# A change to a kernel

A Trainium2 kernel in raw Bass. Each change is traced through the code before it is run; then its result is given, and at the end why.

## The inputs

From the reference program:

~~~python
kernel_name = 'mk_adj_ffn_d1_adj_r2_368e29'
~~~

The reference program's inputs, by name, type and shape:

~~~text
x: float32 [2048, 256]
adj: int32 [2048, 2048]
L0_gnn_W_self: float32 [256, 256]
L0_gnn_b_self: float32 [256]
L0_gnn_W_nb: float32 [256, 256]
L0_gnn_b_nb: float32 [256]
L0_gnn_W_comb: float32 [512, 256]
L0_gnn_b_comb: float32 [256]
L0_ffn_gate_w: float32 [256, 8]
L0_ffn_gate_b: float32 [8]
L0_ffn_w1: float32 [8, 256, 1024]
L0_ffn_b1: float32 [8, 1024]
L0_ffn_w2: float32 [8, 1024, 256]
L0_ffn_b2: float32 [8, 256]
~~~

## The kernel

This version passes the check below. Parts that the changes do not touch are left out, as marked.

~~~python
from contextlib import ExitStack
import concourse.bass as bass
from concourse import mybir
F32 = mybir.dt.float32
F16 = mybir.dt.float16
BF16 = mybir.dt.bfloat16
I32 = mybir.dt.int32
U32 = mybir.dt.uint32
ALU = mybir.AluOpType
ACT = mybir.ActivationFunctionType
AX = mybir.AxisListType.X
RADD = bass.bass_isa.ReduceOp.add
AT = bass.IndirectOffsetOnAxis
P = 128
EPS = 1e-5
TOP_EXP = 15
def wait(eng, sem, value):
    if isinstance(value, int) and value <= 0:
        return
    eng.wait_ge(sem, value)
def gnn_moe_kernel(nc, x, adj, w_self, b_self, w_nb, b_nb, w_comb, b_comb,
                   gate_w, gate_b, w1, b1, w2, b2, out):
    N, D = x.shape
    E, _, I = w1.shape
    KD = D // P
    KI = I // P
    NT = N // P
    HJ = NT // 2
    SLOT_TILES = (2 * N + E * (P - 1)) // P
    BLOCKS = N // P
    ROW = D + 2
    assert NT == 2 * E and BLOCKS * E == P and KD == 2
    hrows = nc.dram_tensor("hrows", [N, ROW], F32, kind="Internal").ap()
    idtab = nc.dram_tensor("idtab", [P, P], I32, kind="Internal").ap()
    idtab_flat = idtab.rearrange("b (s a) -> (b s) a", a=1)
    with ExitStack() as ctx:
        def sb(name, shape, dt):
            return ctx.enter_context(nc.sbuf_tensor(name, shape, dt))
        def psum(name, shape, dt):
            return ctx.enter_context(nc.psum_tensor(name, shape, dt))
        def sem(name):
            return ctx.enter_context(nc.semaphore(name))
# ... lines 43 to 45 left out
        XH = sb("XH", [P, NT, D + 2], F16)
        XL = sb("XL", [P, NT, D], F16)
# ... lines 48 to 59 left out
        NB = E * KI + 2 * KD
# ... lines 61 to 69 left out
        ident_f = sb("ident_f", [P, P], F32)
        ident_b = sb("ident_b", [P, P], BF16)
        ident_h = sb("ident_h", [P, P], F16)
        before = sb("before", [P, P], BF16)
# ... lines 74 to 89 left out
        h32 = sb("h32", [P, D], F32)
        hT = sb("hT", [P, KD, P], F32)
        hrow = sb("hrow", [P, 2, ROW], F32)
# ... lines 93 to 110 left out
        ediff = sb("ediff", [P, 1], F32)
        eplus = sb("eplus", [P, 1], F32)
        gate0 = sb("gate0", [P, 1], F32)
# ... lines 114 to 147 left out
        tcol = sb("tcol", [P, 3], F32)
        blk_i = sb("blk_i", [P, 1], I32)
        expert_blk = sb("expert_blk", [P, E], F32)
        ids = sb("ids", [P, P], I32)
        tok_i = sb("tok_i", [P, 2, P], I32)
        tok_f = sb("tok_f", [P, 3, P], F32)
        beyond = sb("beyond", [P, P], F32)
        tile_src = sb("tile_src", [P, SLOT_TILES], I32)
        tile_dst = sb("tile_dst", [P, SLOT_TILES], I32)
        ids_now = sb("ids_now", [P, 2, 2], I32)
        src_now = sb("src_now", [P, 2], I32)
        dst_now = sb("dst_now", [P, 2], I32)
        tile_choice = sb("tile_choice", [P, SLOT_TILES], F32)
        tile_expert = sb("tile_expert", [1, SLOT_TILES], I32)
# ... lines 162 to 174 left out
        bank = [psum(f"bank{i}", [P, 512], F32) for i in range(8)]
# ... lines 176 to 212 left out
        s_hst = [sem(f"s_hst{u}") for u in range(2)]
        s_idst = [sem(f"s_idst{u}") for u in range(2)]
# ... lines 215 to 228 left out
        s_h = sem("s_h")
# ... lines 230 to 234 left out
        s_gate = sem("s_gate")
        s_shift = sem("s_shift")
        s_pexp = sem("s_pexp")
        s_vdiff = sem("s_vdiff")
        s_ediff = sem("s_ediff")
        s_meta = sem("s_meta")
        s_chosen = sem("s_chosen")
        s_rank = sem("s_rank")
        s_dest = sem("s_dest")
        s_hlo = sem("s_hlo")
        s_hhi = sem("s_hhi")
        s_sq = sem("s_sq")
        s_fro = sem("s_fro")
        s_scl = sem("s_scl")
        s_frc = sem("s_frc")
        s_scale = sem("s_scale")
        s_whi = sem("s_whi")
        s_wlo = sem("s_wlo")
        s_cnt = sem("s_cnt")
        s_tab = sem("s_tab")
        s_blk = sem("s_blk")
        s_ids = sem("s_ids")
        s_tokf = sem("s_tokf")
        s_tabT = sem("s_tabT")
        s_table = sem("s_table")
        s_prm = sem("s_prm")
        s_param = sem("s_param")
        s_b2 = sem("s_b2")
        s_xg = [sem(f"s_xg{u}") for u in range(2)]
        s_src = sem("s_src")
        s_idn = sem("s_idn")
        s_dst = sem("s_dst")
        s_xgT = sem("s_xgT")
        s_xgc = sem("s_xgc")
        s_wsel = sem("s_wsel")
# ... lines 270 to 285 left out
        def stage_w(u):
            return w_stage[:, u].rearrange("p (k i) -> p k i", k=KD if u == 0 else KI)
        def wsplit(u, e):
            if u == 0:
                hi, lo = W1H[:, e], W1L[:, e]
            else:
                hi, lo = W2S[:, e, :, 0:D], W2S[:, e, :, D:2 * D]
            return hi.rearrange("p a k i -> p (a k) i"), lo.rearrange("p a k i -> p (a k) i")
        ROUTE_LAST = NT + 1
        SLOT_LAST = NT + 2
        LAST = NT + 3
        def graph_steps(eng, step):
            for s in range(6):
                step(s, s % 2, s // 2)
            with eng.Fori(0, NT // 2 - 5) as q:
                for u in range(2):
                    step(q * 2 + (6 + u), u, q + 3)
            for s in range(NT - 4, LAST + 1):
                step(s, s % 2, s // 2)
        def is_step(s, lo, hi):
            return not isinstance(s, int) or lo <= s <= hi
        def slot_steps(eng, step, new_round=None, rounds=(SLOT_TILES - 3) // 4, end=SLOT_TILES):
            step(0, 0, 0)
            step(1, 1, 0)
            with eng.Fori(0, rounds) as q:
                if new_round:
                    new_round()
                for j in range(4):
                    step(q * 4 + (2 + j), j % 2, q * 2 + (1 + j // 2), j == 3)
            if new_round:
                new_round()
            for t in range(2 + 4 * rounds, end):
                step(t, t % 2, t // 2)
# ... lines 319 to 321 left out
        def _(sp):
# ... lines 323 to 333 left out
            def load_w(i, u, k):
                src = w1_t if u == 0 else w2_t
                e = k
                sp.dma_start(stage_w(u), src[bass.ds(e, 1)].rearrange("a p k i -> p (a k) i")).then_inc(s_w[u], 16)
            load_w(0, 0, 0)
            load_w(1, 1, 0)
            def step(s, u, k):
                if isinstance(s, int) and s == NT - 1:
                    sp.wait_ge(s_tr[1], NT)
                    sp.dma_start(b2_all, b2.rearrange("e d -> (e d)").partition_broadcast(P).rearrange("p (e d) -> p e d", e=E)).then_inc(s_b2, 16)
                if is_step(s, 0, NT - 1):
                    wait(sp, s_h, s - 1)
                    wait(sp, s_x1st[u], 16 * k)
                    sp.dma_start(x1[:, u], x_t[bass.ds(s, 1)].rearrange("t p d -> p (t d)")).then_inc(s_x[u], 16)
                if is_step(s, 1, NT - 2):
                    wait(sp, s_wlo, s)
                    load_w(s + 1, 1 - u, k + u)
                if is_step(s, 1, NT):
                    wait(sp, s_x1, s)
                    sp.dma_start(out_t[bass.ds(s - 1, 1)].rearrange("t p d -> p (t d)"), x1[:, 1 - u]).then_inc(s_x1st[1 - u], 16)
                if is_step(s, 2, ROUTE_LAST):
                    wait(sp, s_hlo, s - 1)
                    wait(sp, s_meta, s - 1)
                    sp.dma_start(hrows_t[bass.ds(s - 2, 1)].rearrange("t p d -> p (t d)"), hrow[:, u]).then_inc(s_hst[u], 16)
            graph_steps(sp, step)
            sp.wait_ge(s_whi, NT)
            sp.wait_ge(s_agg, NT)
            sp.wait_ge(s_table, 2)
            def step(t, u, k, last_of_round=False):
                e = sp.value_load(tile_expert[0:1, bass.ds(t, 1)], min_val=0, max_val=E - 1)
                wait(sp, s_mm1[1], t - 1)
                sp.dma_start(w1h_now[:, u], W1H[:, bass.ds(e, 1)].rearrange("p a k i -> p (a k) i")).then_inc(s_wnow[u], 16)
            slot_steps(sp, step)
        @block.gpsimd
        def _(pool):
            for t in (ident_f, ident_b, ident_h):
                pool.memset(t[:], 0.0).then_inc(s_gps, 1)
            pool.memset(before[:], 1.0).then_inc(s_gps, 1)
            pool.memset(zero_ids[:], 0).then_inc(s_gps, 1)
            pool.wait_ge(s_gps, 5)
            pool.dma_start(idtab, zero_ids[:]).then_inc(s_idz, 16)
            def load_adj(s, u):
                pool.dma_start(adj_rows[:, u], adj_t[bass.ds(s, 1)].rearrange("t p j -> p (t j)")).then_inc(s_adj[u], 16)
            load_adj(0, 0)
            load_adj(1, 1)
            for t in (ident_f, ident_b, ident_h):
                pool.affine_select(out=t[:], in_=t[:], compare_op=ALU.not_equal, fill=1.0, base=0,
                                   pattern=[[-1, P]], channel_multiplier=1).then_inc(s_const, 1)
# ... lines 382 to 386 left out
            pool.memset(minus_half[:], -0.5).then_inc(s_const, 1)
            pool.iota(iota_e[:], pattern=[[1, E]], base=0, channel_multiplier=0, allow_small_or_imprecise_dtypes=True).then_inc(s_const, 1)
            pool.iota(expert_base[:], pattern=[[N, E]], base=0, channel_multiplier=0, allow_small_or_imprecise_dtypes=True).then_inc(s_const, 1)
            pool.iota(expert_blk[:], pattern=[[BLOCKS, E]], base=0, channel_multiplier=0, allow_small_or_imprecise_dtypes=True).then_inc(s_const, 1)
            pool.iota(iota_p[:], pattern=[[0, 1]], base=0, channel_multiplier=1, allow_small_or_imprecise_dtypes=True).then_inc(s_const, 1)
            pool.iota(iota_f[:], pattern=[[1, P]], base=0, channel_multiplier=0, allow_small_or_imprecise_dtypes=True).then_inc(s_const, 1)
            pool.iota(slot_ids[:].rearrange("p (t c) -> p t c", c=2), pattern=[[2 * P, NT], [1, 2]], base=0, channel_multiplier=2).then_inc(s_const, 1)
            pool.wait_ge(s_const, 14)
            for g in range(4):
                part = slice(4 * g, 4 * g + 4)
                pool.wait_ge(s_lnv, g + 1)
                pool.tensor_tensor(ln_rs[:, part], ln_ve[:, part], minus_half[:, part], ALU.pow).then_inc(s_rstd, 1)
            pool.wait_ge(s_idz, 16)
            pool.wait_ge(s_tr[1], 1)
            load_adj(2, 0)
            pool.wait_ge(s_b1q, 2)
            pool.partition_all_reduce(b1fro[:], b1q[:], P, RADD).then_inc(s_b1f, 1)
            def step(s, u, k):
                if is_step(s, 4, LAST):
                    wait(pool, s_dest, s - 3)
                    pool.nop(nofuse=True)
                    pool.tensor_copy(ids_now[:, u], slot_ids[:, bass.ds((s - 4) * 2, 2)]).then_inc(s_idn, 1)
                    wait(pool, s_idn, s - 3)
                    pool.nop(nofuse=True)
                    for c in range(2):
                        pool.indirect_dma_start(out=idtab_flat, out_offset=AT(ap=dest_i[:, u, c:c + 1], axis=0),
                                                in_=ids_now[:, u, c:c + 1], in_offset=None).then_inc(s_idst[u], 16)
                if is_step(s, 2, ROUTE_LAST):
                    wait(pool, s_hst[u], 16 * (k - 1))
                    pool.nop(nofuse=True)
                    wait(pool, s_h, s - 1)
                    pool.nop(nofuse=True)
                    halves = hrow[:, u, 0:D].bitcast(F16)
                    pool.tensor_copy(halves[:, 0:D], h32[:]).then_inc(s_hhi, 1)
                    wait(pool, s_hhi, s - 1)
                    pool.nop(nofuse=True)
                    pool.tensor_tensor(halves[:, D:2 * D], h32[:], halves[:, 0:D], ALU.subtract).then_inc(s_hlo, 1)
                if is_step(s, 0, NT - 4):
                    wait(pool, s_tr[1], s + 2)
                    pool.nop(nofuse=True)
                    load_adj(s + 3, 1 - u)
                if is_step(s, 1, NT):
                    wait(pool, s_ve, s)
                    pool.nop(nofuse=True)
                    pool.tensor_tensor(rs2[:, 1 - u:2 - u], ve2[:, 1 - u:2 - u], minus_half[:, 0:1], ALU.pow).then_inc(s_pow, 1)
                    wait(pool, s_pow, s)
                    pool.nop(nofuse=True)
                    pool.tensor_scalar(nmr2[:, 1 - u:2 - u], rs2[:, 1 - u:2 - u], mv2[:, 1 - u, 0:1], -1.0, ALU.mult, ALU.mult).then_inc(s_rs, 1)
                if is_step(s, 0, NT - 1):
                    wait(pool, s_sq, s + 1)
                    pool.nop(nofuse=True)
                    pool.partition_all_reduce(fro_now[:, u:u + 1], ssq[:, u:u + 1], P, RADD).then_inc(s_fro, 1)
            graph_steps(pool, step)
            for u in range(2):
                pool.wait_ge(s_idst[u], 32 * (NT // 2))
            pool.wait_ge(s_blk, 1)
            pool.indirect_dma_start(out=ids[0:SLOT_TILES, :], out_offset=None, in_=idtab,
                                    in_offset=AT(ap=blk_i[0:SLOT_TILES, 0:1], axis=0)).then_inc(s_ids, 16)
            for u in range(2):
                pool.wait_ge(s_hst[u], 16 * (NT // 2))
                pool.wait_ge(s_x1st[u], 16 * (NT // 2))
            pool.wait_ge(s_table, 1)
            def gather(t, u):
                pool.tensor_copy(src_now[:, u:u + 1], tile_src[:, bass.ds(t, 1)]).then_inc(s_src, 1)
                wait(pool, s_src, t + 1)
                pool.nop(nofuse=True)
                pool.indirect_dma_start(out=xg[:, u], out_offset=None, in_=hrows,
                                        in_offset=AT(ap=src_now[:, u:u + 1], axis=0)).then_inc(s_xg[u], 16)
            def gather_next(t, u):
                wait(pool, s_wsel, t - 1)
                pool.nop(nofuse=True)
                wait(pool, s_xgT, t - 1)
                pool.nop(nofuse=True)
                gather(t, u)
            gather(0, 0)
            gather(1, 1)
            pool.wait_ge(s_table, 4)
            gather_next(2, 0)
            def scatter(t, u):
                pool.tensor_copy(dst_now[:, u:u + 1], tile_dst[:, bass.ds(t, 1)]).then_inc(s_dst, 1)
                wait(pool, s_dst, t + 1)
                pool.nop(nofuse=True)
                wait(pool, s_yg, t + 1)
                pool.nop(nofuse=True)
                wait(pool, s_add, 16 * t)
                pool.nop(nofuse=True)
                pool.indirect_dma_start(out=out, out_offset=AT(ap=dst_now[:, u:u + 1], axis=0),
                                        in_=yg[:, u], in_offset=None, bounds_check=N - 1, oob_is_err=False,
                                        compute_op=ALU.add).then_inc(s_add, 16)
            def step(t, u, k, last_of_round=False):
                if is_step(t, 0, SLOT_TILES - 4):
                    gather_next(t + 3, 1 - u)
                if is_step(t, 1, SLOT_TILES):
                    scatter(t - 1, 1 - u)
            slot_steps(pool, step, rounds=(SLOT_TILES - 7) // 4, end=SLOT_TILES + 1)
            pool.wait_ge(s_add, 16 * SLOT_TILES)
        @block.scalar
        def _(act):
            def high(g):
                act.wait_ge(s_xn, g + 1)
                act.activation(XH[:, 4 * g:4 * g + 4, 0:D], x0[:, 4 * g:4 * g + 4], ACT.Copy).then_inc(s_xh, 1)
            high(0)
            for i, (src, dst) in enumerate(((bank[2], selfT), (bank[3], nbT))):
                act.wait_ge(s_setT, i + 1)
                act.activation(dst, src[:].rearrange("p (k d) -> p k d", k=KD), ACT.Copy).then_inc(s_setTc, 1)
            for g in range(1, 4):
                high(g)
            for i, (src, dst) in enumerate(((bank[4], ws_prod), (bank[5], wn_prod))):
                act.wait_ge(s_setP, i + 1)
                act.activation(dst[:], src[:].rearrange("p (k d) -> p k d", k=KD), ACT.Copy).then_inc(s_setPc, 1)
            def step(s, u, k):
                if is_step(s, 1, NT):
                    wait(act, s_pre, s)
                    wait(act, s_rdeg, s)
                    wait(act, s_prec, s - 1)
                    act.activation(mean_nb[:], pre_ps[:, 0:D], ACT.Copy, scale=rdeg[:, 1 - u:2 - u]).then_inc(s_nb, 1)
                if is_step(s, 2, ROUTE_LAST):
                    wait(act, s_ht, s - 1)
                    wait(act, s_lg, s - 2)
                    act.activation(hT[:], hT_ps, ACT.Copy).then_inc(s_htc, 1)
                if is_step(s, 0, NT - 1):
                    wait(act, s_agg, s + 1)
                    wait(act, s_pre, s)
                    act.activation(cT[:], agg_ps[u][:].rearrange("p (k s) -> p k s", s=P), ACT.Copy).then_inc(s_ctc, 1)
                if is_step(s, 1, NT):
                    hi, _ = wsplit(1 - u, bass.ds(k if u else k - 1, 1))
                    wait(act, s_scale, s)
                    act.activation(hi, stage_w(1 - u), ACT.Copy,
                                   scale=w_scale[:, bass.ds(s - 1, 1)].bitcast(F32)).then_inc(s_whi, 1)
                if is_step(s, 2, ROUTE_LAST):
                    wait(act, s_shift, s - 1)
                    act.activation(pexp[:], lshift[:], ACT.Exp, accum_out=psum_e[:]).then_inc(s_pexp, 1)
                if is_step(s, 0, NT - 1):
                    junk, _ = wsplit(u, bass.ds(k, 1))
                    wait(act, s_w[u], 16 * (k + 1))
                    wait(act, s_frc, s - 1)
                    act.activation(junk, stage_w(u), ACT.Square, accum_out=ssq[:, u:u + 1]).then_inc(s_sq, 1)
                if is_step(s, 1, NT):
                    wait(act, s_rs, s)
                    wait(act, s_ht, s - 1)
                    wait(act, s_hlo, s - 1)
                    act.activation(h32[:], x1[:, 1 - u], ACT.Identity, bias=nmr2[:, 1 - u:2 - u], scale=rs2[:, 1 - u:2 - u]).then_inc(s_h, 1)
                if is_step(s, 2, ROUTE_LAST):
                    wait(act, s_vdiff, s - 1)
                    act.activation(ediff[:], vdiff[:], ACT.Exp).then_inc(s_ediff, 1)
            graph_steps(act, step)
            act.wait_ge(s_param, 1)
            act.wait_ge(s_wlo, NT)
            act.wait_ge(s_table, 2)
            def step(t, u, k, last_of_round=False):
                e = act.value_load(tile_expert[0:1, bass.ds(t, 1)], min_val=0, max_val=E - 1)
                for half in range(2):
                    wait(act, s_mm1[half], t + 1)
                    wait(act, s_hidl[half], t)
                    for c in range(4 * half, 4 * half + 4):
                        src = bank[1 + 2 * u + half][:, (c % 4) * P:(c % 4 + 1) * P]
                        ins = act.activation(act32[:, c], src, ACT.Relu, scale=scaleA[:, bass.ds(e, 1)],
                                             bias=biasA[:, bass.ds(e, 1), c:c + 1].rearrange("p a c -> p (a c)"))
                    ins.then_inc(s_act[half], 1)
            slot_steps(act, step)
        @block.vector
        def _(dve):
            def mask(s, u, half):
                wait(dve, s_tr[half], s + 1)
                wait(dve, s_agg, s - 1)
                dve.tensor_scalar(maskT[:, u, HJ * half:HJ * (half + 1)], mask_ps[half], 0.0, None,
                                  ALU.is_gt).then_inc(s_mask[half], 1)
            for g in range(7):
# ... lines 555 to 558 left out
                if 1 <= g < 5:
# ... lines 560 to 563 left out
                    dve.wait_ge(s_aggr, 4 * g)
                    dve.tensor_scalar(ln_ve[:, part], ln_mv[:, part, 1], EPS, None, ALU.add).then_inc(s_lnv, 1)
                if 2 <= g < 6:
                    dve.wait_ge(s_rstd, g - 1)
# ... lines 568 to 581 left out
            PIECES = 4
            PIECE = KD * I // PIECES
# ... lines 584 to 596 left out
            GATE = 11
            SLOT = 3
            LN = 2
# ... lines 600 to 602 left out
            for i in range(2 * KD):
                dve.tensor_scalar(bias_cols[:, i], ones_b[:], bT[:, E * KI + i:E * KI + i + 1], None, ALU.mult).then_inc(s_bcols, 1)
            dve.tensor_tensor(b1sq, bT[:, 0:E * KI], bT[:, 0:E * KI], ALU.mult).then_inc(s_b1s, 1)
            dve.wait_ge(s_b1s, 1)
            dve.tensor_reduce(b1q[:], b1sq.rearrange("p (e c) -> p e c", e=E), AX, ALU.add).then_inc(s_b1q, 1)
            def step(s, u, k):
                o = 1 - u
                if is_step(s, 1, NT):
                    col = bass.ds(s - 1, 1)
                    wait(dve, s_fro, s)
                    dve.tensor_scalar(half_exp[:, col], fro_now[:, o:o + 1].bitcast(I32), 24, None, ALU.logical_shift_right).then_inc(s_scl, 1)
                    dve.tensor_copy(fro[:, col], fro_now[:, o:o + 1]).then_inc(s_frc, 1)
                    wait(dve, s_scl, s)
                    dve.tensor_scalar(w_scale[:, col], half_exp[:, col], -float(2 ** 23), float((189 + TOP_EXP) * 2 ** 23),
                                      ALU.mult, ALU.add).then_inc(s_scale, 1)
                if isinstance(s, int) and s == 0:
                    mask(1, 1, 0)
                    mask(1, 1, 1)
                    dve.wait_ge(s_setP, 3)
                    dve.tensor_tensor(bias[:], bank[6][:, 0:D], bias[:], ALU.add).then_inc(s_bias, 1)
                low = (s - 1, o, k if u else k - 1) if is_step(s, 1, NT - 1) else None
                pieces = 0
                def low_pieces(n):
                    nonlocal pieces
                    for i in range(pieces, min(pieces + n, PIECES) if low else 0):
                        low_part(*low, i)
                        pieces = i + 1
# ... lines 630 to 633 left out
                if finishes:
                    wait(dve, s_nb, c + 1)
                    dve.tensor_tensor(pre[:], mean_nb[:], pre_ps[:, D:2 * D], ALU.add).then_inc(s_prec, 1)
                if finishes:
                    wait(dve, s_prec, c + 1)
                    wait(dve, s_x[o], 16 * (k + u))
                    dve.scalar_tensor_tensor(out=x1[:, o], in0=pre[:], scalar=0.0, in1=x1[:, o],
                                             op0=ALU.max, op1=ALU.add).then_inc(s_x1, 1)
                if finishes:
                    wait(dve, s_x1, c + 1)
# ... lines 644 to 649 left out
                if slots:
                    wait(dve, s_rank, s - 2)
                    dve.tensor_tensor(place[:], rank_ps, expert_base[:], ALU.add).then_inc(s_slot, 1)
                if routes:
                    dve.tensor_tensor(lg[:], lg_ps, gb[:], ALU.add).then_inc(s_lgc, 1)
                if finishes:
                    wait(dve, s_ln, f + 2)
                    dve.tensor_scalar(ve2[:, o:o + 1], mv2[:, o, 1:2], EPS, None, ALU.add).then_inc(s_ve, 1)
                if counts:
                    wait(dve, s_agg, s + 1)
                    wait(dve, s_nb, s - 1)
                    dve.tensor_scalar(deg[:, u:u + 1], deg_ps, 1.0, None, ALU.max).then_inc(s_deg, 1)
                if routes:
                    wait(dve, s_lgc, r + 1)
                    dve.tensor_reduce(lmax[:], lg[:], AX, ALU.max).then_inc(s_gate, 1)
                if counts:
                    wait(dve, s_deg, s + 1)
                    dve.reciprocal(rdeg[:, u:u + 1], deg[:, u:u + 1]).then_inc(s_rdeg, 1)
                if slots:
                    dve.tensor_tensor(chosen_sum[:], chosen_sum[:], chosen[:, o], ALU.add).then_inc(s_slot, 1)
                    wait(dve, s_slot, (s - 3) * SLOT + 2)
                    for c in range(2):
                        ins = dve.tensor_tensor_reduce(pjunk[:, c], place[:], pick[:, o, c], 1.0, 0.0, ALU.mult, ALU.add, dest[:, c:c + 1])
                    ins.then_inc(s_slot, 1)
                if routes:
                    wait(dve, s_gate, g + 1)
                    dve.tensor_scalar(lshift[:], lg[:], lmax[:], None, ALU.subtract).then_inc(s_shift, 1)
                if slots:
                    wait(dve, s_slot, (s - 3) * SLOT + 3)
                    wait(dve, s_idst[o], 32 * (k - 2 + u))
                    dve.tensor_copy(dest_i[:, o], dest[:]).then_inc(s_dest, 1)
                low_pieces(1)
                if routes:
                    wait(dve, s_pexp, r + 1)
                    dve.reciprocal(prec[:], psum_e[:]).then_inc(s_gate, 1)
                    low_pieces(1)
                    wait(dve, s_gate, g + 2)
                    dve.tensor_scalar(prob[:], pexp[:], prec[:], None, ALU.mult).then_inc(s_gate, 1)
                    low_pieces(1)
                    wait(dve, s_gate, g + 3)
                    dve.nop(nofuse=True)
                    dve.max(top[:], prob[:]).then_inc(s_gate, 1)
                    low_pieces(1)
                    wait(dve, s_gate, g + 4)
                    dve.tensor_tensor(vdiff[:], top[:, 1:2], top[:, 0:1], ALU.subtract).then_inc(s_vdiff, 1)
                    dve.max_index(top_i[:], top[:], prob[:]).then_inc(s_gate, 1)
                if is_step(s, 0, NT - 3):
                    mask(s + 2, u, 0)
                if routes:
                    wait(dve, s_gate, g + 5)
                    dve.tensor_copy(top_f[:], top_i[:, 0:2]).then_inc(s_gate, 1)
                    wait(dve, s_ediff, r + 1)
                    dve.tensor_scalar(eplus[:], ediff[:], 1.0, None, ALU.add).then_inc(s_gate, 1)
                if is_step(s, 0, NT - 3):
                    mask(s + 2, u, 1)
                if routes:
                    wait(dve, s_gate, g + 6)
                    for c in range(2):
                        dve.tensor_scalar(pick[:, u, c], iota_e[:], top_f[:, c:c + 1], None, ALU.is_equal).then_inc(s_gate, 1)
                    wait(dve, s_gate, g + 7)
                    dve.reciprocal(gate0[:], eplus[:]).then_inc(s_gate, 1)
                    wait(dve, s_gate, g + 9)
                    wait(dve, s_rank, r - 1)
                    dve.tensor_tensor(chosen[:, u], pick[:, u, 0], pick[:, u, 1], ALU.add).then_inc(s_chosen, 1)
                    wait(dve, s_gate, g + 10)
                    wait(dve, s_hst[u], 16 * (k - 1))
                    meta = hrow[:, u, D:ROW]
                    dve.tensor_copy(meta[:, 0:1], gate0[:]).then_inc(s_gate, 1)
                    dve.scalar_tensor_tensor(out=meta[:, 1:2], in0=ediff[:], scalar=-1.0, in1=gate0[:],
                                             op0=ALU.add, op1=ALU.mult).then_inc(s_meta, 1)
                low_pieces(PIECES)
            graph_steps(dve, step)
            dve.wait_ge(s_cnt, 1)
            n = 0
            def link(*group):
                nonlocal n
                for ins in group:
                    ins.then_inc(s_tab, 1)
                    n += 1
                dve.wait_ge(s_tab, n)
            link(dve.tensor_copy(cnt[:], cnt_ps))
            link(dve.tensor_scalar(cnt_i[:], cnt[:], float(P - 1), None, ALU.add))
            link(dve.tensor_scalar(tiles_i[:], cnt_i[:], 7, None, ALU.logical_shift_right))
            link(dve.tensor_copy(ntile[:], tiles_i[:]))
# ... lines 734 to 744 left out
            link(*[dve.tensor_tensor_reduce(tjunk[:, i], t[:], owns[:], 1.0, 0.0, ALU.mult, ALU.add, tcol[:, i:i + 1])
                   for i, t in enumerate((blk, left, iota_e))])
            dve.tensor_copy(blk_i[:], tcol[:, 0:1]).then_inc(s_blk, 1)
            dve.wait_ge(s_b1f, 1)
            m = 0
            def plink(ins):
                nonlocal m
                ins.then_inc(s_prm, 1)
                m += 1
                dve.wait_ge(s_prm, m)
            step_bits = float(2 ** 23)
            by_tensor = "p (e u) -> p e u"
            plink(dve.tensor_scalar(w_inv[:], half_exp[:], step_bits, float((65 - TOP_EXP) * 2 ** 23), ALU.mult, ALU.add))
            plink(dve.tensor_scalar(hq[:], b1fro[:], 2.0, None, ALU.mult))
            plink(dve.scalar_tensor_tensor(out=hq[:], in0=fro[:].rearrange(by_tensor, u=2)[:, :, 0], scalar=2.0 * D, in1=hq[:],
                                           op0=ALU.mult, op1=ALU.add))
            plink(dve.tensor_scalar(h_half[:], hq[:].bitcast(I32), 24, None, ALU.logical_shift_right))
            plink(dve.tensor_scalar(h_scale[:], h_half[:], -step_bits, float((189 + TOP_EXP) * 2 ** 23), ALU.mult, ALU.add))
            plink(dve.tensor_scalar(h_inv[:], h_half[:], step_bits, float((65 - TOP_EXP) * 2 ** 23), ALU.mult, ALU.add))
            inv = w_inv[:].bitcast(F32).rearrange(by_tensor, u=2)
            plink(dve.tensor_tensor(scaleA[:], h_scale[:].bitcast(F32), inv[:, :, 0], ALU.mult))
            plink(dve.tensor_tensor(scaleY[:], h_inv[:].bitcast(F32), inv[:, :, 1], ALU.mult))
            hs = h_scale[:].bitcast(F32)
            dve.tensor_tensor(biasA[:], b1T, hs.unsqueeze(2).to_broadcast([P, E, KI]), ALU.mult).then_inc(s_param, 1)
            R = SLOT_TILES
            link(dve.tensor_scalar(beyond[0:R, :], iota_f[0:R, :], tcol[0:R, 1:2], 2.0 * N, ALU.is_ge, ALU.mult))
            dve.wait_ge(s_ids, 16)
            link(dve.tensor_scalar(tok_i[0:R, 0], ids[0:R, :], 1, None, ALU.logical_shift_right),
                 dve.tensor_scalar(tok_i[0:R, 1], ids[0:R, :], 1, None, ALU.bitwise_and))
            link(dve.tensor_copy(tok_f[0:R, 0], tok_i[0:R, 0]),
                 dve.tensor_copy(tok_f[0:R, 2], tok_i[0:R, 1]))
            dve.tensor_tensor(tok_f[0:R, 1], tok_f[0:R, 0], beyond[0:R, :], ALU.add).then_inc(s_tokf, 1)
            dve.wait_ge(s_tabT, 1)
            dve.tensor_copy(tile_src[:], bank[4][:, 0:R]).then_inc(s_table, 1)
            dve.tensor_copy(tile_expert[:], bank[4][0:1, 192:192 + R]).then_inc(s_table, 1)
            dve.tensor_copy(tile_dst[:], bank[4][:, 64:64 + R]).then_inc(s_table, 1)
            dve.tensor_copy(tile_choice[:], bank[4][:, 128:128 + R]).then_inc(s_table, 1)
            dve.wait_ge(s_table, 4)
            for i in range(PIECES):
                low_part(NT - 1, 1, E - 1, i)
            dve.wait_ge(s_b2, 16)
            def rows_turned(t, u):
                wait(dve, s_xgT, t + 1)
                wait(dve, s_mm1[1], t - 1)
                dve.tensor_copy(xgT[:, u], bank[0][:, 0:2 * P].bitcast(F16).rearrange("p (j s) -> p j s", s=P)).then_inc(s_xgc, 1)
                meta = xg[:, u, D:ROW]
                dve.scalar_tensor_tensor(out=gate[:, bass.ds(t, 1)], in0=meta[:, 1:2], scalar=tile_choice[:, bass.ds(t, 1)],
                                         in1=meta[:, 0:1], op0=ALU.mult, op1=ALU.add).then_inc(s_wsel, 1)
            def rows_out(t, u):
                e = dve.value_load(tile_expert[0:1, bass.ds(t, 1)], min_val=0, max_val=E - 1)
                wait(dve, s_mm2, t + 1)
                wait(dve, s_yg, t)
                dve.scalar_tensor_tensor(out=y32, in0=bank[5 + u][:, D:2 * D], scalar=scaleY[:, bass.ds(e, 1)],
                                         in1=b2_all[:, bass.ds(e, 1)].rearrange("p a d -> p (a d)"),
                                         op0=ALU.mult, op1=ALU.add).then_inc(s_ylo, 1)
                wait(dve, s_ylo, t + 1)
                dve.scalar_tensor_tensor(out=y32, in0=bank[5 + u][:, 0:D], scalar=scaleY[:, bass.ds(e, 1)],
                                         in1=y32, op0=ALU.mult, op1=ALU.add).then_inc(s_y32, 1)
                wait(dve, s_y32, t + 1)
                wait(dve, s_wsel, t + 1)
                if not isinstance(t, int) or t >= 2:
                    wait(dve, s_add, (t - 1) * 16)
                dve.tensor_scalar(yg[:, u], y32, gate[:, bass.ds(t, 1)], None, ALU.mult).then_inc(s_yg, 1)
            rows_turned(0, 0)
            def step(t, u, k, last_of_round=False):
                for half in range(2):
                    part = slice(4 * half, 4 * half + 4)
                    wait(dve, s_act[half], t + 1)
                    wait(dve, s_mm2, t - 1)
                    dve.tensor_copy(hid_h[:, u, part], act32[:, part]).then_inc(s_hidh[half], 1)
                    wait(dve, s_hidh[half], t + 1)
                    dve.tensor_tensor(hid_l[:, u, part], act32[:, part], hid_h[:, u, part], ALU.subtract).then_inc(s_hidl[half], 1)
                    if half == 0 and is_step(t, 0, SLOT_TILES - 2):
                        rows_turned(t + 1, 1 - u)
                if not isinstance(t, int) or t >= 1:
                    rows_out(t - 1, 1 - u)
# ... lines 821 to 823 left out
        def _(pe):
            def transpose_rows(s, u, k):
                wait(pe, s_adj[u], 16 * (k + 1))
                for half in range(2):
                    wait(pe, s_mask[half], s)
                    for j in range(HJ):
                        at = (half * HJ + j) * P
                        ins = pe.transpose(mask_ps[half][:, j], adj_rows[:, u, at:at + P], ident_b[:])
                    ins.then_inc(s_tr[half], 1)
            def aggregate(s, u, half):
                for j in range(HJ * half, HJ * (half + 1)):
                    if isinstance(s, int) and s == 0 and j % 4 == 0:
                        pe.wait_ge(s_xl, j // 4 + 1)
                    for kd in range(KD):
                        cols = slice(kd * P, (kd + 1) * P)
                        pe.matmul(agg_ps[u][:, cols], XH[:, j, cols], maskT[:, u, j], start=(j == 0 and kd == 0), stop=False)
                        pe.matmul(agg_ps[u][:, cols], XL[:, j, cols], maskT[:, u, j], start=False, stop=(j == NT - 1 and kd == KD - 1))
# ... lines 841 to 850 left out
            for i, (src, dst) in enumerate(((selfT, bank[4]), (nbT, bank[5]))):
# ... lines 852 to 857 left out
                if i == 0:
                    pe.wait_ge(s_small, 96)
                    pe.transpose(bank[7][:, 0:NB], b_rows, ident_f[0:NB, 0:NB]).then_inc(s_b1T, 1)
            def bias_product():
                pe.wait_ge(s_bcols, 2 * KD)
                for i in range(2 * KD):
                    ins = pe.matmul(bank[6][:, 0:D], bias_cols[:, i], raw_comb[:, i], start=(i == 0), stop=(i == 2 * KD - 1))
                ins.then_inc(s_setP, 1)
                pe.wait_ge(s_setPc, 2)
                pe.wait_ge(s_bias, 1)
                pe.wait_ge(s_b1q, 1)
            def step(s, u, k):
                if is_step(s, 0, NT - 1):
                    wait(pe, s_mask[0], s + 1)
                    wait(pe, s_ctc, s - 1)
                    aggregate(s, u, 0)
                if is_step(s, 0, NT - 2):
                    transpose_rows(s + 1, 1 - u, k + u)
                if is_step(s, 0, NT - 1):
                    wait(pe, s_mask[1], s + 1)
                    aggregate(s, u, 1)
                if is_step(s, 1, NT):
                    wait(pe, s_ctc, s)
                    wait(pe, s_prec, s - 1)
                    for kd in range(KD):
                        pe.matmul(pre_ps[:, 0:D], cT[:, kd], wn_prod[:, kd], start=(kd == 0), stop=(kd == KD - 1))
                    for kd in range(KD):
                        pe.matmul(pre_ps[:, D:2 * D], cT[:, KD + kd], ws_prod[:, kd], start=(kd == 0), stop=False)
                    pe.matmul(pre_ps[:, D:2 * D], ident_f[:], bias[:], start=False, stop=True).then_inc(s_pre, 1)
                if is_step(s, 2, ROUTE_LAST):
                    wait(pe, s_h, s - 1)
                    wait(pe, s_htc, s - 2)
                    for kd in range(KD):
                        ins = pe.transpose(hT_ps[:, kd], h32[:, kd * P:(kd + 1) * P], ident_f[:])
                    ins.then_inc(s_ht, 1)
                if is_step(s, 0, NT - 1):
                    for kd in range(KD):
                        cols = slice(kd * P, (kd + 1) * P)
                        dst = agg_ps[u][:, D + kd * P:D + (kd + 1) * P]
                        pe.matmul(dst, XH[:, bass.ds(s, 1), cols].rearrange("p a d -> p (a d)"), ident_h[:], start=True, stop=False)
                        ins = pe.matmul(dst, XL[:, bass.ds(s, 1), cols].rearrange("p a d -> p (a d)"), ident_h[:], start=False, stop=True)
                    if isinstance(s, int) and s == 0:
                        pe.wait_ge(s_setPc, 1)
                    wait(pe, s_rdeg, s)
                    for j in range(NT):
                        ins = pe.matmul(deg_ps, maskT[:, u, j], XH[:, j, D:D + 1], start=(j == 0), stop=(j == NT - 1))
                    ins.then_inc(s_agg, 1)
                if isinstance(s, int) and s == 0:
                    bias_product()
                if is_step(s, 3, SLOT_LAST):
                    wait(pe, s_chosen, s - 2)
                    wait(pe, s_dest, s - 3)
                    wait(pe, s_lgc, s - 2)
                    pe.matmul(rank_ps, before[:], chosen[:, 1 - u], start=True, stop=False)
                    pe.matmul(rank_ps, ones_b[:], chosen_sum[:], start=False, stop=True).then_inc(s_rank, 1)
                if is_step(s, 2, ROUTE_LAST):
                    wait(pe, s_htc, s - 1)
                    wait(pe, s_lgc, s - 2)
                    for kd in range(KD):
                        ins = pe.matmul(lg_ps, hT[:, kd], gw[:, kd], start=(kd == 0), stop=(kd == KD - 1))
                    ins.then_inc(s_lg, 1)
            graph_steps(pe, step)
            pe.wait_ge(s_dest, NT)
            pe.matmul(cnt_ps, ones_b[:], chosen_sum[:], start=True, stop=True).then_inc(s_cnt, 1)
            pe.wait_ge(s_tokf, 1)
            R = SLOT_TILES
            for i in range(3):
                pe.transpose(bank[4][:, 64 * i:64 * i + R], tok_f[0:R, i], ident_f[0:R, 0:R])
            pe.transpose(bank[4][0:1, 192:192 + R], tcol[0:R, 2:3], ident_f[0:R, 0:R]).then_inc(s_tabT, 1)
            def turn_rows(t, u, k):
                wait(pe, s_xg[u], 16 * (k + 1))
                for j in range(4):
                    ins = pe.transpose(bank[0][:, 64 * j:64 * (j + 1)].bitcast(F16), xg[:, u, j * 64:(j + 1) * 64].bitcast(F16), ident_h[:])
                ins.then_inc(s_xgT, 1)
            def expert_of(t):
                return pe.value_load(tile_expert[0:1, bass.ds(t, 1)], min_val=0, max_val=E - 1)
            def up(e, t, u, c):
                if c == 0:
                    wait(pe, s_xgc, t + 1)
                dst = bank[1 + 2 * u + c // 4][:, (c % 4) * P:(c % 4 + 1) * P]
                for kd in range(KD):
# ... lines 939 to 943 left out
                    ins = pe.matmul(dst, lo, xgT[:, u, kd], start=False, stop=(kd == KD - 1))
                if c % 4 == 3:
                    ins.then_inc(s_mm1[c // 4], 1)
            def down(e, t, u, c):
                if c % 4 == 0:
                    wait(pe, s_hidl[c // 4], t + 1)
                both = W2S[:, bass.ds(e, 1), c].rearrange("p a d -> p (a d)")
                hi = W2S[:, bass.ds(e, 1), c, 0:D].rearrange("p a d -> p (a d)")
                pe.matmul(bank[5 + u][:], hid_h[:, u, c], both, start=(c == 0), stop=False)
                ins = pe.matmul(bank[5 + u][:, 0:D], hid_l[:, u, c], hi, start=False, stop=(c == KI - 1))
                if c == KI - 1:
                    ins.then_inc(s_mm2, 1)
            pe.wait_ge(s_table, 2)
            turn_rows(0, 0, 0)
            pe.wait_ge(s_wlo, NT)
            pe.wait_ge(s_wnow[0], 16)
            e_last = e_next = None
            def new_round():
                nonlocal e_last, e_next
                e_last = e_next = None
            def step(t, u, k, last_of_round=False):
                nonlocal e_last, e_next
                e_now = expert_of(t) if e_next is None else e_next
                if e_last is None and is_step(t, 1, SLOT_TILES):
                    e_last = expert_of(t - 1)
                for c in range(KI):
                    if c == KI - 1 and is_step(t, 0, SLOT_TILES - 2):
                        wait(pe, s_wnow[1 - u], 16 * (k + u + 1))
                    up(e_now, t, u, c)
                    if is_step(t, 1, SLOT_TILES):
                        down(e_last, t - 1, 1 - u, c)
                    if c == 3 and is_step(t, 0, SLOT_TILES - 2):
                        turn_rows(t + 1, 1 - u, k + u)
                    if c == 5:
                        e_next = expert_of(t + 1) if is_step(t, 0, SLOT_TILES - 2) and not last_of_round else None
                e_last = e_now
# ... lines 980 to 982 left out
_INS = ['x', 'adj', 'L0_gnn_W_self', 'L0_gnn_b_self', 'L0_gnn_W_nb', 'L0_gnn_b_nb', 'L0_gnn_W_comb', 'L0_gnn_b_comb',
        'L0_ffn_gate_w', 'L0_ffn_gate_b', 'L0_ffn_w1', 'L0_ffn_b1', 'L0_ffn_w2', 'L0_ffn_b2']
_OUTS = [((2048, 256), 'float32')]
def kernel(**inputs):
# ... lines 987 to 992 left out
    for name in _INS:
        a = _np.ascontiguousarray(inputs[name])
        arrays[f"in_{name}_dram"] = a
        args.append(nc.dram_tensor(f"in_{name}_dram", a.shape, _mybir.dt.from_np(a.dtype), kind="ExternalInput").ap())
    for i, (shape, dtype) in enumerate(_OUTS):
        dt = _mybir.dt.from_np(_np.dtype(dtype))
        args.append(nc.dram_tensor(f"out_{i}_dram", shape, dt, kind="ExternalOutput").ap())
# ... lines 1000 to 1004 left out
~~~

## The check

Each version is built for the chip and then run in the instruction-level simulator with its race detector on. The run must end, and the outputs must be finite and agree with the reference within bounds. A version can fail by a data race, a semaphore race, a deadlock, NaN or inf, wrong values, a read of memory that it has not written, or a refusal by the build. The simulator fills memory that was never written with NaN and refuses most reads of bytes that still belong to an earlier tile.

## Change 1, to the kernel above

~~~diff
--- before.py
+++ after.py
@@ -254,6 +254,7 @@
         s_tab = sem("s_tab")
         s_blk = sem("s_blk")
         s_ids = sem("s_ids")
+        s_tok = sem("s_tok")
         s_tokf = sem("s_tokf")
         s_tabT = sem("s_tabT")
         s_table = sem("s_table")
@@ -358,7 +359,7 @@
             graph_steps(sp, step)
             sp.wait_ge(s_whi, NT)
             sp.wait_ge(s_agg, NT)
-            sp.wait_ge(s_table, 2)
+            sp.wait_ge(s_table, 1)
             def step(t, u, k, last_of_round=False):
                 e = sp.value_load(tile_expert[0:1, bass.ds(t, 1)], min_val=0, max_val=E - 1)
                 wait(sp, s_mm1[1], t - 1)
@@ -403,21 +404,24 @@
             pool.partition_all_reduce(b1fro[:], b1q[:], P, RADD).then_inc(s_b1f, 1)
             def step(s, u, k):
                 if is_step(s, 4, LAST):
-                    wait(pool, s_dest, s - 3)
+                    wait(pool, s_idst[u], 32 * (k - 2))
                     pool.nop(nofuse=True)
                     pool.tensor_copy(ids_now[:, u], slot_ids[:, bass.ds((s - 4) * 2, 2)]).then_inc(s_idn, 1)
                     wait(pool, s_idn, s - 3)
+                    pool.nop(nofuse=True)
+                    wait(pool, s_dest, s - 3)
                     pool.nop(nofuse=True)
                     for c in range(2):
                         pool.indirect_dma_start(out=idtab_flat, out_offset=AT(ap=dest_i[:, u, c:c + 1], axis=0),
                                                 in_=ids_now[:, u, c:c + 1], in_offset=None).then_inc(s_idst[u], 16)
                 if is_step(s, 2, ROUTE_LAST):
-                    wait(pool, s_hst[u], 16 * (k - 1))
-                    pool.nop(nofuse=True)
-                    wait(pool, s_h, s - 1)
-                    pool.nop(nofuse=True)
                     halves = hrow[:, u, 0:D].bitcast(F16)
-                    pool.tensor_copy(halves[:, 0:D], h32[:]).then_inc(s_hhi, 1)
+                    if is_step(s, 2, NT - 1):
+                        wait(pool, s_hst[u], 16 * (k - 1))
+                        pool.nop(nofuse=True)
+                        wait(pool, s_h, s - 1)
+                        pool.nop(nofuse=True)
+                        pool.tensor_copy(halves[:, 0:D], h32[:]).then_inc(s_hhi, 1)
                     wait(pool, s_hhi, s - 1)
                     pool.nop(nofuse=True)
                     pool.tensor_tensor(halves[:, D:2 * D], h32[:], halves[:, 0:D], ALU.subtract).then_inc(s_hlo, 1)
@@ -445,21 +449,21 @@
             for u in range(2):
                 pool.wait_ge(s_hst[u], 16 * (NT // 2))
                 pool.wait_ge(s_x1st[u], 16 * (NT // 2))
-            pool.wait_ge(s_table, 1)
-            def gather(t, u):
-                pool.tensor_copy(src_now[:, u:u + 1], tile_src[:, bass.ds(t, 1)]).then_inc(s_src, 1)
-                wait(pool, s_src, t + 1)
-                pool.nop(nofuse=True)
+            pool.wait_ge(s_table, 2)
+            def gather(u, rows):
                 pool.indirect_dma_start(out=xg[:, u], out_offset=None, in_=hrows,
-                                        in_offset=AT(ap=src_now[:, u:u + 1], axis=0)).then_inc(s_xg[u], 16)
+                                        in_offset=AT(ap=rows, axis=0)).then_inc(s_xg[u], 16)
             def gather_next(t, u):
                 wait(pool, s_wsel, t - 1)
                 pool.nop(nofuse=True)
                 wait(pool, s_xgT, t - 1)
                 pool.nop(nofuse=True)
-                gather(t, u)
-            gather(0, 0)
-            gather(1, 1)
+                pool.tensor_copy(src_now[:, u:u + 1], tile_src[:, bass.ds(t, 1)]).then_inc(s_src, 1)
+                wait(pool, s_src, t - 1)
+                pool.nop(nofuse=True)
+                gather(u, src_now[:, u:u + 1])
+            gather(0, tile_src[:, 0:1])
+            gather(1, tile_src[:, 1:2])
             pool.wait_ge(s_table, 4)
             gather_next(2, 0)
             def scatter(t, u):
@@ -504,6 +508,10 @@
                     wait(act, s_ht, s - 1)
                     wait(act, s_lg, s - 2)
                     act.activation(hT[:], hT_ps, ACT.Copy).then_inc(s_htc, 1)
+                if isinstance(s, int) and NT <= s <= ROUTE_LAST:
+                    act.wait_ge(s_hst[u], 16 * (k - 1))
+                    act.wait_ge(s_h, s - 1)
+                    act.activation(hrow[:, u, 0:D].bitcast(F16)[:, 0:D], h32[:], ACT.Copy).then_inc(s_hhi, 1)
                 if is_step(s, 0, NT - 1):
                     wait(act, s_agg, s + 1)
                     wait(act, s_pre, s)
@@ -532,7 +540,7 @@
             graph_steps(act, step)
             act.wait_ge(s_param, 1)
             act.wait_ge(s_wlo, NT)
-            act.wait_ge(s_table, 2)
+            act.wait_ge(s_table, 1)
             def step(t, u, k, last_of_round=False):
                 e = act.value_load(tile_expert[0:1, bass.ds(t, 1)], min_val=0, max_val=E - 1)
                 for half in range(2):
@@ -698,19 +706,19 @@
                 if routes:
                     wait(dve, s_gate, g + 5)
                     dve.tensor_copy(top_f[:], top_i[:, 0:2]).then_inc(s_gate, 1)
-                    wait(dve, s_ediff, r + 1)
-                    dve.tensor_scalar(eplus[:], ediff[:], 1.0, None, ALU.add).then_inc(s_gate, 1)
                 if is_step(s, 0, NT - 3):
                     mask(s + 2, u, 1)
                 if routes:
                     wait(dve, s_gate, g + 6)
                     for c in range(2):
                         dve.tensor_scalar(pick[:, u, c], iota_e[:], top_f[:, c:c + 1], None, ALU.is_equal).then_inc(s_gate, 1)
-                    wait(dve, s_gate, g + 7)
-                    dve.reciprocal(gate0[:], eplus[:]).then_inc(s_gate, 1)
-                    wait(dve, s_gate, g + 9)
+                    wait(dve, s_ediff, r + 1)
+                    dve.tensor_scalar(eplus[:], ediff[:], 1.0, None, ALU.add).then_inc(s_gate, 1)
+                    wait(dve, s_gate, g + 8)
                     wait(dve, s_rank, r - 1)
                     dve.tensor_tensor(chosen[:, u], pick[:, u, 0], pick[:, u, 1], ALU.add).then_inc(s_chosen, 1)
+                    wait(dve, s_gate, g + 9)
+                    dve.reciprocal(gate0[:], eplus[:]).then_inc(s_gate, 1)
                     wait(dve, s_gate, g + 10)
                     wait(dve, s_hst[u], 16 * (k - 1))
                     meta = hrow[:, u, D:ROW]
@@ -768,15 +776,20 @@
             dve.tensor_tensor(biasA[:], b1T, hs.unsqueeze(2).to_broadcast([P, E, KI]), ALU.mult).then_inc(s_param, 1)
             R = SLOT_TILES
             link(dve.tensor_scalar(beyond[0:R, :], iota_f[0:R, :], tcol[0:R, 1:2], 2.0 * N, ALU.is_ge, ALU.mult))
+            dve.wait_ge(s_tabT, 1)
+            dve.tensor_copy(tile_expert[:], bank[3][0:1, 0:R]).then_inc(s_table, 1)
             dve.wait_ge(s_ids, 16)
-            link(dve.tensor_scalar(tok_i[0:R, 0], ids[0:R, :], 1, None, ALU.logical_shift_right),
-                 dve.tensor_scalar(tok_i[0:R, 1], ids[0:R, :], 1, None, ALU.bitwise_and))
-            link(dve.tensor_copy(tok_f[0:R, 0], tok_i[0:R, 0]),
-                 dve.tensor_copy(tok_f[0:R, 2], tok_i[0:R, 1]))
+            dve.tensor_scalar(tok_i[0:R, 0], ids[0:R, :], 1, None, ALU.logical_shift_right).then_inc(s_tok, 1)
+            dve.tensor_scalar(tok_i[0:R, 1], ids[0:R, :], 1, None, ALU.bitwise_and).then_inc(s_tok, 1)
+            dve.wait_ge(s_tok, 1)
+            dve.tensor_copy(tok_f[0:R, 0], tok_i[0:R, 0]).then_inc(s_tokf, 1)
+            dve.wait_ge(s_tok, 2)
+            dve.tensor_copy(tok_f[0:R, 2], tok_i[0:R, 1]).then_inc(s_tokf, 1)
+            dve.wait_ge(s_tokf, 1)
             dve.tensor_tensor(tok_f[0:R, 1], tok_f[0:R, 0], beyond[0:R, :], ALU.add).then_inc(s_tokf, 1)
-            dve.wait_ge(s_tabT, 1)
-            dve.tensor_copy(tile_src[:], bank[4][:, 0:R]).then_inc(s_table, 1)
-            dve.tensor_copy(tile_expert[:], bank[4][0:1, 192:192 + R]).then_inc(s_table, 1)
+            dve.wait_ge(s_tabT, 2)
+            dve.tensor_copy(tile_src[:], bank[2][:, 0:R]).then_inc(s_table, 1)
+            dve.wait_ge(s_tabT, 3)
             dve.tensor_copy(tile_dst[:], bank[4][:, 64:64 + R]).then_inc(s_table, 1)
             dve.tensor_copy(tile_choice[:], bank[4][:, 128:128 + R]).then_inc(s_table, 1)
             dve.wait_ge(s_table, 4)
@@ -919,11 +932,14 @@
             graph_steps(pe, step)
             pe.wait_ge(s_dest, NT)
             pe.matmul(cnt_ps, ones_b[:], chosen_sum[:], start=True, stop=True).then_inc(s_cnt, 1)
+            R = SLOT_TILES
+            pe.wait_ge(s_blk, 1)
+            pe.transpose(bank[3][0:1, 0:R], tcol[0:R, 2:3], ident_f[0:R, 0:R]).then_inc(s_tabT, 1)
             pe.wait_ge(s_tokf, 1)
-            R = SLOT_TILES
-            for i in range(3):
-                pe.transpose(bank[4][:, 64 * i:64 * i + R], tok_f[0:R, i], ident_f[0:R, 0:R])
-            pe.transpose(bank[4][0:1, 192:192 + R], tcol[0:R, 2:3], ident_f[0:R, 0:R]).then_inc(s_tabT, 1)
+            pe.transpose(bank[2][:, 0:R], tok_f[0:R, 0], ident_f[0:R, 0:R]).then_inc(s_tabT, 1)
+            pe.wait_ge(s_tokf, 3)
+            pe.transpose(bank[4][:, 64:64 + R], tok_f[0:R, 1], ident_f[0:R, 0:R])
+            pe.transpose(bank[4][:, 128:128 + R], tok_f[0:R, 2], ident_f[0:R, 0:R]).then_inc(s_tabT, 1)
             def turn_rows(t, u, k):
                 wait(pe, s_xg[u], 16 * (k + 1))
                 for j in range(4):
@@ -953,7 +969,7 @@
                 ins = pe.matmul(bank[5 + u][:, 0:D], hid_l[:, u, c], hi, start=False, stop=(c == KI - 1))
                 if c == KI - 1:
                     ins.then_inc(s_mm2, 1)
-            pe.wait_ge(s_table, 2)
+            pe.wait_ge(s_table, 1)
             turn_rows(0, 0, 0)
             pe.wait_ge(s_wlo, NT)
             pe.wait_ge(s_wnow[0], 16)
~~~

### Trace

1. The diff, in order.
 - New semaphore `s_tok`.
 - SP waits `s_table` 1 instead of 2.
 - Pool step: `ids_now[:, u]` is guarded by `s_idst[u]`, and `s_dest` is waited for later. The high half copy into `hrow` is kept for s up to NT-1 only.
 - Pool gathers: wait `s_table` 2; tiles 0 and 1 index with `tile_src` directly, the others through `src_now` with `s_src` t-1.
 - Act: copies the high half for s = NT and NT+1, increments `s_hhi`; `s_table` 1.
 - DVE gate chain: `eplus` moves after `pick`, `gate0` after `chosen`.
 - DVE tables: `tile_expert` first from bank[3], `tile_src` from bank[2], the others from bank[4]; `s_tok`, `s_tokf` 1..3, `s_tabT` 1..3.
 - PE: three transpose groups, into banks 3, 2 and 4; `s_table` 1.

2. Constants: N = 2048 and P = 128 give NT = 16, E = 8, SLOT_TILES = (4096 + 1016)//128 = 39, ROUTE_LAST = 17, LAST = 19. One more semaphore joins the list.

3. Does the early `ids_now` copy overwrite a row that a scatter still reads? At s=4 and s=5, k=2, the wait value is 0 and the halves are new. At s=6, k=3: `s_idst[0]` ≥ 32, which is both DMAs of s=4 in full. At s=11 (q=2, u=1, k=5): 96, the six DMAs of s=5, 7, 9. At s=19, k=9, u=1: 224, seven pairs from s=5 to 17. No other DMA on that semaphore is in flight, so the full count is meant, as the Trainium skill's DMA page demands. Then `wait(pool, s_dest, s - 3)` still precedes the scatter. DVE produces that count at its step s-1 into `dest_i[:, o]`, with o equal to Pool's u. Both operands are ordered.

4. `s_hhi` now has two incrementing engines. Can a wait be met by the wrong one? Pool gives counts 1..14 at s=2..15. Act gives 15 at s=16 after `act.wait_ge(s_h, 15)`. The 15th `s_h` comes from act's step 15, which waited `s_hlo` ≥ 14; Pool's 14th `s_hlo` follows its wait on `s_hhi` 14. So count 15 comes after count 14 and after its wait. At s=17 act waits `s_h` 16, whose instruction waited `s_hlo` 15, which follows Pool's wait on `s_hhi` 15. Every increment is ordered. In the symbolic loop (s=6..11) Pool's `is_step` is true and act's `isinstance` is false, so exactly one engine copies.

5. Memory of the moved copy. At s=16, u=0, k=8: `s_hst[0]` ≥ 112 is the seven stores of s=2..14. At s=17: `s_hst[1]` ≥ 112 is the stores of s=3..15. Pool's subtract at 16 and 17 has lost its own waits on `s_hst` and `s_h`, but `s_hhi` s-1 comes from the act instruction behind both. `h32` is rewritten at act step 16 after `s_hlo` ≥ 15, so after both reads. The output is an F16 view in SBUF, legal for act, and DVE writes only columns D:ROW.

6. Does act block at 16? The store of s=14 needs `s_hlo` 13, `s_meta` 13 and SP's earlier waits `s_wlo` 14 and `s_x1` 14. Those depend on act steps up to 14, issued earlier in act's queue. At 17 the store of s=15 needs `s_meta` 14, from DVE step 15, which needs act's exp of step 15. Act's own `h32` write in step 16 waits `s_hlo` 15, and the new copy precedes it in the queue. There is no cycle.

7. Gate chain with GATE = 11. Increments are now lmax 1, prec 2, prob 3, max 4, max_index 5, top_f 6, pick 7 and 8, eplus 9, gate0 10, meta 11. Waits: g+6 before `pick` covers `top_f`; g+8 before `chosen` covers both picks; g+9 before the reciprocal covers `eplus`; g+10 before `meta` covers `gate0`. The total stays 11, so the next g still fits. `eplus` waits `s_ediff` r+1 before reading. `ediff` is rewritten only after the next `s_vdiff`, issued on DVE after the meta ops and behind the next round's waits.

8. Token tables. `s_tok` 1 precedes the copy of `tok_i` 0, `s_tok` 2 the copy of `tok_i` 1. `s_tokf` 1 is `tok_f` 0, then 2 is `tok_f` 2, 3 is `tok_f` 1. The sum waits `s_tokf` 1 and `beyond` was linked. PE waits 1 for `tok_f` 0 and 3 for the rest. DVE is a strict FIFO and all these increments are its own, so the counts name the right instruction.

9. Is `tcol` complete when PE transposes it after `s_blk` 1? All three columns were written inside a `link`, which waits before `blk_i` is copied. Rows 0:39 are all written. Nothing later writes `tcol`.

10. Are banks 3 and 2 free then? The names over the banks stand in left-out lines. The last graph readers can still be checked: PE itself waited `s_ctc` 16 (agg) and `s_htc` 16 (hT). `pre_ps` is read by act under `s_nb` 16 and by DVE before `s_prec` 16, which leads to `s_dest` 16. DVE's reads of masks, degree, rank, logits and `cnt_ps` all precede `s_blk` in its FIFO, the last under a `link`. Whatever bank holds these, its reads are done. `b1T` may lie anywhere not printed; its source was transposed into bank[7], which the new transposes leave untouched.

11. Collisions within the tail. DVE reads bank[3] after `s_tabT` 1, while PE can next write bank[2]. DVE reads bank[2] after 2, while PE writes bank[4]. Bank[4] is read after 3. PE then starts `turn_rows(0)` in bank[0]. Each PE write and DVE read sits in its own bank, so no pair meets.

12. Do the slot matmuls overwrite a table before it is read? `up` for t=0 writes banks 1 and 2; it comes after `turn_rows(0)`, which waits `s_xg[0]` 16, whose gather waited `s_table` 2, so `tile_src` is copied. Also `s_xgc` 1 comes after DVE's `dve.wait_ge(s_table, 4)`. Hence banks 3 and 4, written at t=1, are drained too.

13. `s_table` order is now expert 1, src 2, dst 3, choice 4. SP, act and PE read only `tile_expert` and wait 1. Pool reads `tile_src` after 2 and `tile_dst` after 4. SP may fill `w1h_now` sooner, but its guards `s_whi` 16 and `s_agg` 16 remain. Whether that buffer overlays another is in left-out lines; nothing printed between the old and new point touches it.

14. Direct gathers: `tile_src[:, 0:1]` is a static I32 [P, 1] slice like `dest_i[:, u, c:c + 1]`, and is never rewritten. `src_now` first serves t=2: `s_src` 1 = t-1; t=3: 2; t=38: 37. At t=4 the slot's reader, gather 2, is finished, because `s_xgT` ≥ 3 needs its `s_xg[0]`. `xg[:, 0]` at t=2 waits `s_wsel` 1 and `s_xgT` 1.

15. Deadlock in the tail: DVE waits `s_tabT` 1 after giving `s_blk` 1; PE's first transpose needs `s_blk` only. PE's `s_tokf` 1 and 3 need `s_ids`, from Pool, which needs `s_blk` and the scatters. `s_tabT` 2 and 3 follow. The chain is acyclic.

16. Weighing. No fault was found. The riskiest new access is act's write into `hrow` with its increment of the shared `s_hhi`; it is closed by `act.wait_ge(s_hst[u], 16 * (k - 1))` and by `wait(act, s_hlo, s - 1)` in front of each `h32` write together with `act.wait_ge(s_h, s - 1)`. The residual risk is the unprinted bank and buffer names. The forecast is a pass.

Verdict before the run: it passes the check (chance of passing: 90 in 100).

### Result

The version passed the check.

## Why change 1 passed

A near version failed with a data race:

~~~text
PsumBankConflict: PSUM bank conflict (core 0): DVE READ(bank4) and the earlier PE WRITE(bank4) both use PSUM bank 4, partitions 0-31, and nothing orders them: the earlier instruction is PE instruction #1802 and engine DVE is only synchronized with PE instructions through #1800.
Prior Instruction I-5278 :  PE Matmult out=[dt.float32@bank4_set+128:[[512, 128], [1, 39]]] in=[dt.float32@ident_f_set:[[128, 39], [1, 39]], dt.float32@tok_f_set+256:[[384, 39], [1, 128]]] start_tensor_calc=True stop_tensor_calc=True is_transpose=True tile_size=(64, 128) tile_position=(0, 0)  update:S[s_tabT]++1
[cut]
~~~

From that version to this one:

~~~diff
--- before.py
+++ after.py
@@ -778,5 +778,5 @@
             link(dve.tensor_scalar(beyond[0:R, :], iota_f[0:R, :], tcol[0:R, 1:2], 2.0 * N, ALU.is_ge, ALU.mult))
             dve.wait_ge(s_tabT, 1)
-            dve.tensor_copy(tile_expert[:], bank[4][0:1, 192:192 + R]).then_inc(s_table, 1)
+            dve.tensor_copy(tile_expert[:], bank[3][0:1, 0:R]).then_inc(s_table, 1)
             dve.wait_ge(s_ids, 16)
             dve.tensor_scalar(tok_i[0:R, 0], ids[0:R, :], 1, None, ALU.logical_shift_right).then_inc(s_tok, 1)
@@ -789,5 +789,5 @@
             dve.tensor_tensor(tok_f[0:R, 1], tok_f[0:R, 0], beyond[0:R, :], ALU.add).then_inc(s_tokf, 1)
             dve.wait_ge(s_tabT, 2)
-            dve.tensor_copy(tile_src[:], bank[4][:, 0:R]).then_inc(s_table, 1)
+            dve.tensor_copy(tile_src[:], bank[2][:, 0:R]).then_inc(s_table, 1)
             dve.wait_ge(s_tabT, 3)
             dve.tensor_copy(tile_dst[:], bank[4][:, 64:64 + R]).then_inc(s_table, 1)
@@ -935,7 +935,7 @@
             R = SLOT_TILES
             pe.wait_ge(s_blk, 1)
-            pe.transpose(bank[4][0:1, 192:192 + R], tcol[0:R, 2:3], ident_f[0:R, 0:R]).then_inc(s_tabT, 1)
+            pe.transpose(bank[3][0:1, 0:R], tcol[0:R, 2:3], ident_f[0:R, 0:R]).then_inc(s_tabT, 1)
             pe.wait_ge(s_tokf, 1)
-            pe.transpose(bank[4][:, 0:R], tok_f[0:R, 0], ident_f[0:R, 0:R]).then_inc(s_tabT, 1)
+            pe.transpose(bank[2][:, 0:R], tok_f[0:R, 0], ident_f[0:R, 0:R]).then_inc(s_tabT, 1)
             pe.wait_ge(s_tokf, 3)
             pe.transpose(bank[4][:, 64:64 + R], tok_f[0:R, 1], ident_f[0:R, 0:R])
~~~

The easiest place to break is the tail. PE waits `s_tokf` 3 before its last two transposes, and DVE gives that count before it waits `s_tabT` 2 and copies `tile_src`. So once `s_tabT` is 2, the copy and those transposes can run together.

The near version kept all of them in bank 4. Its message names a DVE read of bank 4 against PE #1802, whose input `tok_f_set+256` and output `bank4_set+128` make it the `tok_f[0:R, 2]` transpose. DVE was synchronized only through #1800, the `tok_f[0:R, 0]` transpose that gives the second `s_tabT`. The reader is therefore the `tile_src` copy. Columns 0:39 and 128:167 are disjoint, yet the Trainium skill's PSUM page and the message both go by bank and quadrant.

This version writes and reads those rows in `bank[2]`, so the overlap no longer shares a bank. The `tile_dst` and `tile_choice` copies in bank 4 wait for `s_tabT` 3. The move of `tile_expert` to `bank[3]` does not answer the named pair: its DVE copy is issued before the copy that gives `s_tokf` 1, for which PE waits. In the starting kernel one `s_tabT` increment followed all four transposes, so every read came after them. No chip run is shown.

The trace in hindsight. The forecast was right. Step 11 decided it: "DVE reads bank[2] after 2, while PE writes bank[4]" is exactly the overlap that the near version put in one bank. Step 12 closes the later reuse of banks 2, 3 and 4. Step 10 rested partly on left-out bank names, and step 13 on an unseen layout of `w1h_now`; the pass settles both for the simulator only. Step 16 ranked the `hrow` copy as riskiest, while the near failure lay in the bank split of step 11.

To carry over. When one completion wait over several PE transposes is split into stages, check each early VectorE read against the PE writes of the later stages by PSUM bank and quadrant, since disjoint columns of one bank still conflict.
